# A change to a kernel

A Trainium2 kernel in raw Bass. Each change is traced through the code before it is run; then its result is given, and at the end why.

## The inputs

From the reference program:

~~~python
kernel_name = 'mk_flamingo_gated_d2_seqx_r8_daa9d4'
~~~

The reference program's inputs, by name, type and shape:

~~~text
x: float32 [16, 64, 256]
ctx_2048: float32 [16, 64, 256]
g_xattn: float32 [2]
g_ffn: float32 [2]
L0_xattn_ln_w: float32 [256]
L0_xattn_ln_b: float32 [256]
L0_xattn_wq: float32 [2048, 256]
L0_xattn_wq_scale: float32 []
L0_xattn_q_in_scale: float32 [256]
L0_xattn_wqx: float32 [2048, 256]
L0_xattn_wqx_scale: float32 []
L0_xattn_qx_in_scale: float32 [256]
L0_xattn_wk: float32 [1024, 256]
L0_xattn_wk_scale: float32 []
L0_xattn_k_in_scale: float32 [256]
L0_xattn_wv: float32 [1024, 256]
L0_xattn_wv_scale: float32 []
L0_xattn_v_in_scale: float32 [256]
L0_xattn_w_kv_x: float32 [2048, 256]
L0_xattn_qln_w: float32 [128]
L0_xattn_qln_b: float32 [128]
L0_xattn_kln_w: float32 [128]
L0_xattn_kln_b: float32 [128]
L0_xattn_qxln_w: float32 [128]
L0_xattn_qxln_b: float32 [128]
L0_xattn_kxln_w: float32 [128]
L0_xattn_kxln_b: float32 [128]
L0_xattn_wproj: float32 [256, 4096]
L0_xattn_proj_w_scale: float32 []
L0_xattn_proj_in_scale: float32 []
L0_xattn_proj_smooth: float32 [4096]
L0_ffn_router_w: float32 [32, 256]
L0_ffn_w_gate: float32 [32, 256, 96]
L0_ffn_w_up: float32 [32, 256, 96]
L0_ffn_w_down: float32 [32, 96, 256]
L1_xattn_gamma: float32 []
L1_ffn_gate_W_packed: int32 [2048, 128]
L1_ffn_gate_scales: float32 [2048, 8]
L1_ffn_up_W_packed: int32 [2048, 128]
L1_ffn_up_scales: float32 [2048, 8]
L1_ffn_down_W_packed: int32 [256, 1024]
L1_ffn_down_scales: float32 [256, 64]
~~~

## The kernel

This version passes the check below. Parts that the changes do not touch are left out, as marked.

~~~python
from contextlib import ExitStack
import numpy as np
import concourse.bass as bass
from concourse import mybir
ALU = mybir.AluOpType
ACT = mybir.ActivationFunctionType
AX = mybir.AxisListType
F32 = mybir.dt.float32
F32R = mybir.dt.float32r
BF16 = mybir.dt.bfloat16
U16 = mybir.dt.uint16
FP8 = mybir.dt.float8e4
I32 = mybir.dt.int32
P = 128
BATCH, SEQ, HID = 16, 64, 256
TOKENS = BATCH * SEQ
# ... lines 17 to 30 left out
def keep_busy(nc, k, bank, count):
    for _ in range(count):
        nc.tensor.matmul(k.ps[:, bank, :].rearrange("p (r n) -> p r n", r=4), k.ident[:],
                         k.ident[:].unsqueeze(1).broadcast_to([P, 4, P]), start=True, stop=True)
# ... lines 35 to 63 left out
def gated_attention(nc, k, a):
    x, ident, vec, ps = k.x, k.ident, k.vec, k.ps
    with ExitStack() as st:
# ... lines 67 to 91 left out
        qT = sb("qT", [P, 2, BATCH, HPG, SEQ], F32)
# ... lines 93 to 116 left out
        PROJ, S_BANK, PT_BANK, CAT_BANK = 0, 4, 5, 6
# ... lines 118 to 131 left out
        def _(sp):
# ... lines 133 to 151 left out
        def _(pe):
            mm = nc.tensor.matmul
            def project(h, i):
# ... lines 155 to 164 left out
                for bank, col, width, kind, wcol in ((0, 0, 256, 0, 0), (0, 256, 256, 1, 256), (1, 0, 128, 2, 512),
# ... lines 166 to 171 left out
                    for j, (c, left, w) in enumerate(steps):
                        last = mm(ps[:, first + bank, col:col + width], left[:, c, tokens], w[:, c, wcol:wcol + width],
                                  start=(j == 0), stop=(j == len(steps) - 1))
                last.then_inc(s["proj_ready"], 1)
            def turn_tile(h, i):
                n, bank = 4 * h + i, PROJ + 2 * (i % 2)
                pe.wait_ge(s["normed"], n + 1)
                for j in range(4):
                    last = nc.tensor.transpose(ps[:, bank, j * P:j * P + P], qn[:, i % 2, j, :], ident[:])
                last.then_inc(s["tq_ready"], 1)
                for j in range(2):
                    last = nc.tensor.transpose(ps[:, bank + 1, j * P:j * P + P], qn[:, i % 2, 4 + j, :], ident[:])
                last.then_inc(s["tk_ready"], 1)
            def scores(u, r):
# ... lines 186 to 192 left out
                for b in range(8):
                    batch = 8 * (u % 2) + b
                    for head in range(HPG):
                        last = mm(ps[SEQ * head:SEQ * head + SEQ, S_BANK, b * SEQ:b * SEQ + SEQ], qT[:, r, batch, head, :],
# ... lines 197 to 206 left out
            def values(u, r):
# ... lines 208 to 212 left out
                elif u < LAST:
# ... lines 214 to 217 left out
                for pair in range(4):
                    for b in range(2):
                        rows = slice(64 * b, 64 * b + 64)
                        last = mm(ps[:, cat_bank(u, r) + b, pair * P:pair * P + P], v_rows[rows, u % 3, pair, col:col + HD],
# ... lines 222 to 224 left out
            def outputs(u):
                pe.wait_ge(s["catq_ready"], 2 * u + 2)
                pe.wait_ge(s["wp_lo_done"], u // 2 + 1)
                for j in range(2):
                    for q in range(2):
                        t = 2 * j + q
                        steps = [(f, w) for f in range(2 * HPG) for w in (wp_hi, wp_lo)]
                        for n, (f, w) in enumerate(steps):
                            last = mm(ps[:, out_bank(u) + j, q * HID:q * HID + HID],
# ... lines 234 to 236 left out
            def last_outputs(r):
# ... lines 238 to 242 left out
                for t in range(4):
                    steps = [(h, w) for h in range(HPG) for w in (wp_hi, wp_lo)]
                    for n, (h, w) in enumerate(steps):
                        last = mm(ps[:, LAST_BANKS[t], 0:HID], catq_of(LAST)[:, r, h, t * P:t * P + P], w[:, HPG * r + h, :],
# ... lines 247 to 302 left out
        def _(act):
# ... lines 304 to 315 left out
            def squares(h, i):
# ... lines 317 to 321 left out
                for j in range(6):
                    bank = PROJ + 2 * (i % 2) + j // 4
                    last = nc.scalar.activation(square[:, i % 2, j, :], ps[:, bank, (j % 4) * P:(j % 4) * P + P], ACT.Square,
# ... lines 325 to 443 left out
        def _(pool):
# ... lines 445 to 487 left out
        def _(dve):
# ... lines 489 to 525 left out
            def normalise(h, i):
                n, bank = 4 * h + i, PROJ + 2 * (i % 2)
# ... lines 528 to 530 left out
                nc.vector.tensor_tensor(qn[:, i % 2, 0:4, :], ps[:, bank, :].rearrange("p (h d) -> p h d", h=4),
                                        rstd[:, i % 2, 0:4].unsqueeze(2).broadcast_to([P, 4, HD]), ALU.mult)
                dve.wait_ge(s["v_copied"], n + 1)
                nc.vector.tensor_tensor(qn[:, i % 2, 4:6, :], ps[:, bank + 1, 0:256].rearrange("p (h d) -> p h d", h=2),
# ... lines 535 to 577 left out
            def add_to_rows(first, count):
                rows = x[:, first:first + count, :].rearrange("p t o -> p (t o)")
                nc.vector.scalar_tensor_tensor(rows, acc[:, first:first + count, :].rearrange("p t o -> p (t o)"), out_scale[:, 0:1],
# ... lines 581 to 623 left out
                if ahead and h % 2 == 1:
                    weights_low(g + 1, 0)
                if is_unit(h - 2):
                    quantise(h - 2, 1)
                if is_unit(h - 1):
                    shift(h - 1, 1)
                if here:
                    normalise(h, 2)
                if is_unit(h - 2):
                    add_outputs(h - 2, 0)
                if here:
                    normalise(h, 3)
                if is_unit(h - 2):
                    add_outputs(h - 2, 1)
                if here:
                    queries(h, 2)
                if ahead and h % 2 == 1:
                    weights_low(g + 1, 1)
                if ahead and h % 2 == 0:
                    sum_weights(g + 1, 1)
                    centre_weights(g + 1, 1)
                if h % 2 == 1 and h < LAST:
                    output_weights_low(g)
                if is_unit(h - 1) and h < LAST:
                    totals(h - 1, 1)
                if h == 0:
                    quantise_rows(3)
                if is_unit(h - 1) and h < LAST:
                    quantise(h - 1, 0)
            row_stats(nc, dve, x, stats, mv, s["stats_done"], 0, ready=lambda n: (s[f"x_in{n // 4}"], 16))
            dve.wait_ge(s["v_in"], 16)
            nc.vector.reciprocal(r_in[:], vec[:, V_IN:V_IN + 8]).then_inc(s["params_ready"], 1)
            nc.vector.reciprocal(r_smooth[:], vec[:, V_SMOOTH:V_SMOOTH + 2 * HEADS].rearrange("p (a h) -> p a h", a=2)
                                 ).then_inc(s["params_ready"], 1)
            for t in range(4):
                nc.vector.tensor_scalar(w_scale[:, CH * t:CH * t + CH], vec[:, V_IN + CH * t:V_IN + CH * t + CH],
                                        vec[:, S_WQ + t:S_WQ + t + 1], None, ALU.mult).then_inc(s["params_ready"], 1)
            row_scale(nc, dve, x, h_rows, mv, row_std, s["row_std_done"], 1, s["row_normed"])
            for c in range(CH):
                sum_weights(0, c)
                centre_weights(0, c)
            quantise_rows(0)
            for c in range(CH):
                weights_low(0, c)
            for c in range(CH):
                dve.wait_ge(s["c_high"], c + 1)
                nc.vector.tensor_tensor(ctx_lo[:, c, :], ctx_in[:, c, :], ctx_hi[:, c, :].bitcast(F32), ALU.subtract
                                        ).then_inc(s["c_low"], 1)
            quantise_rows(1)
            dve.wait_ge(s["acc_zeroed"], 1)
            for h in range(UNITS):
                step(h)
            tail()
class TurnedNorm:
    def __init__(self, nc, k, st, name, interleaved):
        sb = lambda n, shape, dt: st.enter_context(nc.sbuf_tensor(name + n, shape, dt))
        sem = lambda n: st.enter_context(nc.semaphore(name + n))
        self.nc, self.k, self.interleaved = nc, k, interleaved
        self.h = sb("h", [P, TILES, HID], F32)
        self.stats = sb("stats", [P, TILES, 6], F32)
        self.mv = sb("mv", [P, TILES, 2], F32)
        self.rstd = sb("rstd", [P, TILES], F32)
        self.stats_done, self.rstd_step, self.normed, self.turned, self.high, self.low = [
            sem(n) for n in ("stats_done", "rstd_step", "row_normed", "rows_turned", "h_high", "h_low")]
    def vector_stats(self, dve, halves=(0, 1)):
        row_stats(self.nc, dve, self.k.x, self.stats, self.mv, self.stats_done, 0, halves=halves)
    def gpsimd(self, pool, halves=(0, 1)):
        row_rstd(self.nc, pool, self.mv, self.rstd, self.k.half_neg, self.stats_done, 0, self.rstd_step, 0, halves)
    def vector_rows(self, dve, halves=(0, 1)):
        row_scale(self.nc, dve, self.k.x, self.h, self.mv, self.rstd, self.rstd_step, 0, self.normed, halves)
    def vector_low(self, dve):
        nc, k = self.nc, self.k
        for j in range(2 * CH):
            half, c = divmod(j, CH)
            cols = slice(half * 512, half * 512 + 512)
            dve.wait_ge(self.high, j + 1)
            nc.vector.tensor_tensor(k.hT_lo[:, c, cols], k.ps[:, j, :], k.hT_hi[:, c, cols].bitcast(F32), ALU.subtract
                                    ).then_inc(self.low, 1)
    def tensor(self, pe):
        nc, k = self.nc, self.k
# ... lines 704 to 710 stand in the diff
                src = rows.rearrange("p (j c) -> p c j", c=CH)[:, c, :] if self.interleaved else rows[:, c * P:c * P + P]
                last = nc.tensor.transpose(k.ps[:, j, t * P:t * P + P], src, k.ident[:])
            last.then_inc(self.turned, 1)
    def scalar(self, act):
        nc, k = self.nc, self.k
        for j in range(2 * CH):
            half, c = divmod(j, CH)
            act.wait_ge(self.turned, j + 1)
            nc.scalar.copy(k.hT_hi[:, c, half * 512:half * 512 + 512], k.ps[:, j, :]).then_inc(self.high, 1)
C_HEADS, C_DIM, C_PARTS = 8, 8, 4
C_ROWS = C_DIM * C_PARTS
C_GROUP = P // C_ROWS
class Context:
    def __init__(self, nc, k, a, st):
        sb = lambda n, shape, dt: st.enter_context(nc.sbuf_tensor("context_" + n, shape, dt))
        self.nc, self.k, self.a = nc, k, a
        self.rows = sb("rows", [P, TILES, HID], F32)
        self.split = sb("split", [P, BATCH, HID], F32R)
        self.turned = sb("turned", [P, CH, TOKENS], F32)
        self.spread_in = sb("spread_in", [P, 4, P], F32)
        self.minus_in = sb("minus_in", [P, 2, P], F32)
        self.spread = sb("spread", [P, 4, P], F32R)
        self.minus = sb("minus", [P, 2, P], F32R)
        self.mx = sb("mx", [P, CH, P], F32)
        self.vmask = sb("vmask", [P, 2, CH, C_HEADS, C_ROWS], F32)
        self.gain = sb("gain", [P, 1], F32)
        self.gain_ready = st.enter_context(nc.semaphore("context_gain_ready"))
        self.values_scaled = st.enter_context(nc.semaphore("context_values_scaled"))
        self.rows_in, self.spread_arrived, self.minus_arrived, self.turned_in, self.high, self.zeroed = [
            st.enter_context(nc.semaphore("context_" + n))
            for n in ("rows_in", "spread_arrived", "minus_arrived", "turned_in", "high", "zeroed")]
    def sync(self, sp):
        a = self.a
        sp.dma_start(self.rows[:], a["ctx"].rearrange("b s d -> (b s) d").rearrange("(n p) d -> p n d", p=P)).then_inc(self.rows_in, 16)
        sp.dma_start(self.spread_in[:], a["spread"]).then_inc(self.spread_arrived, 16)
        sp.dma_start(self.minus_in[:], a["minus"]).then_inc(self.minus_arrived, 16)
        sp.dma_start(self.turned[:], a["ctxT"]).then_inc(self.turned_in, 16)
    def scalar(self, act, par):
        act.wait_ge(self.rows_in, 16)
        split_high(self.nc.scalar.copy, self.split, self.rows, 0, TILES, self.high, (par,))
    def scalar_constants(self, act):
        act.wait_ge(self.spread_arrived, 16)
        self.nc.scalar.copy(self.spread[:], self.spread_in[:])
        act.wait_ge(self.minus_arrived, 16)
        self.nc.scalar.copy(self.minus[:], self.minus_in[:])
    def vector(self, dve, par):
        dve.wait_ge(self.high, par + 1)
        split_low(self.nc, self.split, self.rows, 0, TILES, None, (par,))
    def vector_gain(self, dve):
        k = self.k
        self.nc.vector.tensor_scalar(self.gain[:], k.vec[:, S_GAMMA:S_GAMMA + 1], k.gain[:, 1:2], None, ALU.mult).then_inc(self.gain_ready, 1)
    def scalar_values(self, act):
        act.wait_ge(self.turned_in, 16)
        act.wait_ge(self.gain_ready, 1)
        flat = self.turned[:].rearrange("p c t -> p (c t)")
        self.nc.scalar.activation(flat, flat, ACT.Copy, scale=self.gain[:, 0:1]).then_inc(self.values_scaled, 1)
    def gpsimd(self, pool):
        nc = self.nc
        nc.gpsimd.memset(self.vmask[:], 0.0).then_inc(self.zeroed, 1)
        nc.gpsimd.memset(self.mx[:], 0.0)
        pool.wait_ge(self.zeroed, 1)
        for par in range(2):
            for head in range(C_HEADS):
                col = 2 * C_DIM + head // 2 % 2
                nc.gpsimd.memset(self.vmask[:, par, :, head, col:col + 1], 1.0)
def split_high(copy, split, rows, first, last, done, pars=(0, 1)):
    for par in pars:
        dst = split[0:64].rearrange("p (n b) f -> p n b f", b=2)[:, first:last, par]
        copy(dst, rows[64 * par:64 * par + 64, first:last]).then_inc(done, 1)
def split_low(nc, split, rows, first, last, done, pars=(0, 1)):
    for par in pars:
        pairs = split[:].rearrange("p (n b) f -> p n b f", b=2)[:, first:last, par]
        low = nc.vector.tensor_tensor(pairs[64:128], rows[64 * par:64 * par + 64, first:last], pairs[0:64].bitcast(F32), ALU.subtract)
        if done is not None:
            low.then_inc(done, 1)
class Router:
    def __init__(self, nc, k, a, st):
        sb = lambda n, shape, dt: st.enter_context(nc.sbuf_tensor("route_" + n, shape, dt))
        self.nc, self.k, self.a = nc, k, a
        E = EXPERTS
# ... lines 791 to 870 left out
class FourBitWeights:
    WALL = 6 * 2 * P
    def __init__(self, nc, k, a, st):
# ... lines 874 to 876 left out
        self.w_hi = sb("w_hi", [P, 2, self.WALL], F32R)
# ... lines 878 to 880 left out
        self.spread = sb("spread", [P, 3, HID], U16)
# ... lines 882 to 884 left out
        self.s = {n: st.enter_context(nc.semaphore("ffn_" + n))
                  for n in ("w_in0", "w_in1", "unpack", "w_ready", "w_hi_done", "w_lo_done")}
# ... lines 887 to 892 left out
    def unpack(self, dve, j, b, step, free):
        nc, s, base = self.nc, self.s, 4 * (2 * j + b)
        if step == 0:
# ... lines 896 to 899 left out
            nc.vector.scalar_tensor_tensor(self.spread[:], c, 4, c, ALU.logical_shift_left, ALU.bitwise_or).then_inc(s["unpack"], 1)
        elif step == 1:
            dve.wait_ge(s["unpack"], base + 1)
            nc.vector.tensor_scalar(self.mag[:], self.spread[:], 2, 0x1C1C, ALU.logical_shift_left, ALU.bitwise_and).then_inc(s["unpack"], 1)
        elif step == 2:
            dve.wait_ge(s["unpack"], base + 1)
            nc.vector.tensor_scalar(self.sign[:], self.spread[:], 4, 0x8080, ALU.logical_shift_left, ALU.bitwise_and).then_inc(s["unpack"], 1)
        elif step == 3:
# ... lines 908 to 935 left out
    def scalar_ahead(self, act):
        act.wait_ge(self.s["w_ready"], 2)
        act.wait_ge(self.s["w_hi_done"], 1)
        self.nc.scalar.copy(self.w_hi[:, 1, :], self.w_all[:, 1, :]).then_inc(self.s["w_hi_done"], 1)
    def gpsimd_high(self, pool, pieces):
        if 0 in pieces:
            pool.wait_ge(self.s["w_ready"], 1)
        for n in pieces:
            cols = slice(n * LOW_PIECE, n * LOW_PIECE + LOW_PIECE)
            last = self.nc.gpsimd.tensor_copy(self.w_hi[:, 0, cols], self.w_all[:, 0, cols])
        if self.WALL // LOW_PIECE - 1 in pieces:
            last.then_inc(self.s["w_hi_done"], 1)
    def gpsimd_low(self, pool, pieces):
        pool.wait_ge(self.s["w_hi_done"], 1)
        for n in pieces:
            cols = slice(n * LOW_PIECE, n * LOW_PIECE + LOW_PIECE)
            last = self.nc.gpsimd.tensor_tensor(self.w_lo[:, 0, cols], self.w_all[:, 0, cols], self.w_hi[:, 0, cols].bitcast(F32),
                                                ALU.subtract)
        if self.WALL // LOW_PIECE - 1 in pieces:
            last.then_inc(self.s["w_lo_done"], 1)
    def gpsimd_ahead(self, pool):
        self.turn.gpsimd(pool, halves=(0,))
def gated_mlp(nc, k, a, name, moe, gain):
    NBLK = 3 if moe else 2
    STEPS = 8
    WG, WD = NBLK * P, NBLK * HID
    WALL = 2 * CH * WG + WD
    ps, x, ident = k.ps, k.x, k.ident
    func = ACT.Silu if moe else ACT.Gelu_apprx_tanh
    G_BANK, U_BANK, R_BANK, OUT = 0, 1, 2, 4
    with ExitStack() as st:
        sb = lambda n, shape, dt: st.enter_context(nc.sbuf_tensor(name + n, shape, dt))
        sem = lambda n: st.enter_context(nc.semaphore(name + n))
        if moe:
            w_all = sb("w_all", [P, 2, WALL], F32)
            w_hi = sb("w_hi", [P, 2, WALL], F32R)
            w_lo = sb("w_lo", [P, 2, WALL], F32R)
            pick = sb("pick", [3 * EXPERTS, 2, NBLK * P], BF16)
        else:
            w_all, w_hi, w_lo = k.ffn.w_all, k.ffn.w_hi, k.ffn.w_lo
        zero = sb("zero", [P, 512], BF16)
        act_g = sb("act_g", [P, 2, 512], F32)
        inner = sb("inner", [P, 2, 512], F32)
        in_hi = sb("in_hi", [P, 2, 512], F32R)
        in_lo = sb("in_lo", [P, 2, 512], F32R)
        outT = sb("outT", [P, CH, TOKENS], F32)
        turn = TurnedNorm(nc, k, st, name, interleaved=False) if moe else k.ffn.turn
        router = Router(nc, k, a, st) if moe else None
        s = {n: sem(n) for n in ("pick_in0", "pick_in1", "zeroed", "g_ready", "act_done", "u_ready",
                                 "gated", "r_ready", "inner_done", "in_hi_done", "in_lo_done", "d_done", "out_copied", "turned", "x_updated", "stored")}
        s.update({n: sem(n) for n in ("w_in0", "w_in1", "w_hi_done", "w_lo_done")} if moe else k.ffn.s)
        block = st.enter_context(nc.Block())
        used = "gated" if moe else "inner_done"
        @block.sync
        def _(sp):
            def load(j, b, free):
                if free:
                    sp.wait_ge(s["w_lo_done" if moe else "w_ready"], 2 * j + b - 1)
                if moe:
                    sp.dma_start(w_all[:, b, :], a["experts"][2 * j + b]).then_inc(s[f"w_in{b}"], 16)
                    if free:
                        sp.wait_ge(s["r_ready"], 2 * NBLK * (2 * j + b - 1))
                    sp.dma_start(pick[:, b, :], a["pick"][2 * j + b]).then_inc(s[f"pick_in{b}"], 16)
                else:
                    k.ffn.load(sp, j, b)
            if moe:
                router.sync(sp)
                load(0, 0, False)
                load(0, 1, False)
                k.context.sync(sp)
            with sp.Fori(1, STEPS // 2) as j:
                load(j, 0, True)
                load(j, 1, True)
            if not moe:
                out_rows = k.out.rearrange("b s d -> (b s) d").rearrange("(n p) d -> p n d", p=P)
                for q in range(TILES // 2):
                    sp.wait_ge(s["x_updated"], q + 1)
                    sp.dma_start(out_rows[:, 2 * q:2 * q + 2, :], x[:, 2 * q:2 * q + 2, :]).then_inc(s["stored"], 16)
                sp.wait_ge(s["stored"], 16 * (TILES // 2))
        @block.gpsimd
        def _(pool):
            nc.gpsimd.memset(zero[:], 0.0).then_inc(s["zeroed"], 1)
            def low(j, b, free):
                pool.wait_ge(s["w_hi_done"], 2 * j + b + 1)
                for piece in range(0, WALL, LOW_PIECE):
                    cols = slice(piece, piece + LOW_PIECE)
                    last = nc.gpsimd.tensor_tensor(w_lo[:, b, cols], w_all[:, b, cols], w_hi[:, b, cols].bitcast(F32), ALU.subtract)
                last.then_inc(s["w_lo_done"], 1)
            if moe:
                turn.gpsimd(pool)
                low(0, 0, False)
                low(0, 1, False)
                k.context.gpsimd(pool)
            else:
                turn.gpsimd(pool, halves=(1,))
                low(0, 1, False)
            with pool.Fori(1, STEPS // 2) as j:
                low(j, 0, True)
                low(j, 1, True)
# ... lines 1035 to 1041 stand in the diff
                mm(ps[:, OUT + o, :], zero[:, 0:P], zero[:], start=True, stop=False, skip_group_check=True)
            def half_block(j, b, blk, half, first=False):
                v = 2 * NBLK * (2 * j + b) + 2 * blk + half
                tokens = slice(half * 512, half * 512 + 512)
                if blk == 0 and half == 0:
                    pe.wait_ge(s["w_lo_done"], 2 * j + b + 1)
                for sem_free, sem_ready, bank, base in (("act_done", "g_ready", G_BANK, 0), (used, "u_ready", U_BANK, CH * WG)):
                    if not first:
                        pe.wait_ge(s[sem_free], v)
                    steps = [(c, w, h) for c in range(CH) for w, h in ((w_hi, k.hT_hi), (w_lo, k.hT_hi), (w_hi, k.hT_lo))]
                    for n, (c, w, h) in enumerate(steps):
                        col = base + c * WG + blk * P
                        last = mm(ps[:, bank, :], w[:, b, col:col + P], h[:, c, tokens], start=(n == 0), stop=(n == len(steps) - 1))
                    last.then_inc(s[sem_ready], 1)
                if moe:
                    if blk == 0 and half == 0:
                        pe.wait_ge(s[f"pick_in{b}"], 16 * (j + 1))
                    if first:
                        router.tensor_turn(pe)
                        pe.wait_ge(router.rw_copied, 1)
                    else:
                        pe.wait_ge(s["inner_done"], v)
                    mm(ps[:, R_BANK, :], pick[:, b, blk * P:blk * P + P], k.rwT[:, tokens], start=True, stop=True
                       ).then_inc(s["r_ready"], 1)
            def down(j, b, blk, half):
                v = 2 * NBLK * (2 * j + b) + 2 * blk + half
                pe.wait_ge(s["in_lo_done"], v + 1)
                for o in range(CH):
                    for w, h in ((w_hi, in_hi), (w_lo, in_hi), (w_hi, in_lo)):
                        col = 2 * CH * WG + blk * HID + o * P
                        last = mm(ps[:, OUT + 2 * o + half, :], w[:, b, col:col + P], h[:, half, :],
                                  start=False, stop=False, skip_group_check=True)
                last.then_inc(s["d_done"], 1)
            def steps(j, first):
                for b in range(2):
                    for blk in range(NBLK):
                        for half in range(2):
                            n = (b * NBLK + blk) * 2 + half
                            half_block(j, b, blk, half, first=first and n == 0)
                            if n > 0:
                                down(j, (n - 1) // (2 * NBLK), (n - 1) // 2 % NBLK, (n - 1) % 2)
                            elif not first:
                                down(j - 1, 1, NBLK - 1, 1)
            pe.wait_ge(turn.low, 2 * CH)
            if moe:
                router.tensor_logits(pe)
            steps(0, True)
            with pe.Fori(1, STEPS // 2) as j:
                steps(j, False)
            down(STEPS // 2 - 1, 1, NBLK - 1, 1)
            for j in range(2 * CH):
                half, o = divmod(j, CH)
                pe.wait_ge(s["out_copied"], j + 1)
                for t in range(4 * half, 4 * half + 4):
                    bank = t // 2
                    last = nc.tensor.transpose(ps[:, bank, (t % 2) * HID + o * P:(t % 2) * HID + o * P + P],
                                               outT[:, o, t * P:t * P + P], ident[:])
                    if o == CH - 1 and t % 2:
                        last.then_inc(s["turned"], 1)
        @block.scalar
        def _(act):
            def high(j, b, free):
                if moe:
                    act.wait_ge(s[f"w_in{b}"], 16 * (j + 1))
                else:
                    act.wait_ge(s["w_ready"], 2 * j + b + 1)
                if free:
                    act.wait_ge(s["d_done"], 2 * NBLK * (2 * j + b - 1))
                nc.scalar.copy(w_hi[:, b, :], w_all[:, b, :]).then_inc(s["w_hi_done"], 1)
            def unit(j, b, blk, half, first):
                v = 2 * NBLK * (2 * j + b) + 2 * blk + half
                act.wait_ge(s["g_ready"], v + 1)
                if not first:
                    act.wait_ge(s[used], v - 1)
                nc.scalar.activation(act_g[:, half, :], ps[:, G_BANK, :], func).then_inc(s["act_done"], 1)
            def inner_high(j, b, blk, half, first):
                v = 2 * NBLK * (2 * j + b) + 2 * blk + half
                act.wait_ge(s["inner_done"], v + 1)
                if not first:
                    act.wait_ge(s["d_done"], v - 1)
                nc.scalar.copy(in_hi[:, half, :], inner[:, half, :]).then_inc(s["in_hi_done"], 1)
            def steps(j, first):
                for b in range(2):
                    for blk in range(NBLK):
                        for half in range(2):
# ... lines 1127 to 1129 left out
                            elif not first:
                                inner_high(j - 1, 1, NBLK - 1, 1, False)
                            unit(j, b, blk, half, first and n < 2)
                            if moe and first and n == 0:
                                router.scalar_copy(act)
                            if n == 1 and (moe or not first):
                                high(j, 1, not first)
                            if moe and first and n in (2, 4):
                                k.context.scalar(act, n // 2 - 1)
                            if moe and first and n == 6:
                                k.context.scalar_constants(act)
                            if moe and first and n == 8:
# ... lines 1142 to 1144 left out
            if moe:
# ... lines 1146 to 1162 left out
        def _(dve):
            def unit(j, b, blk, half, first):
# ... lines 1165 to 1169 left out
                if moe:
# ... lines 1171 to 1179 left out
            def steps(j, first):
                for b in range(2):
                    for blk in range(NBLK):
                        for half in range(2):
                            n = (b * NBLK + blk) * 2 + half
                            unit(j, b, blk, half, first and n < 2)
                            if moe and first and n in (4, 8):
                                k.context.vector(dve, n // 4 - 1)
                            if not moe and not (isinstance(j, int) and j == STEPS // 2 - 1) and n % (2 * NBLK) > 0:
                                for step in range(2 * (n % (2 * NBLK)) - 2, 2 * (n % (2 * NBLK))):
                                    k.ffn.unpack(dve, j + 1, b, step, True)
            if moe:
# ... lines 1192 to 1197 left out
            else:
                k.ffn.vector_last_stats(dve)
# ... lines 1200 to 1210 left out
def mixture_of_experts(nc, k, a):
    k.context_stack = ExitStack()
    k.context = Context(nc, k, a, k.context_stack)
    with ExitStack() as st:
# ... lines 1215 to 1218 left out
        gated_mlp(nc, k, a, "moe_", moe=True, gain=2)
def nvfp4_mlp(nc, k, a):
    with ExitStack() as st:
# ... lines 1222 to 1224 left out
        gated_mlp(nc, k, a, "ffn_", moe=False, gain=3)
    k.late_stack.close()
    k.context_stack.close()
def channel_attention(nc, k, a):
    x, ident, vec, ps = k.x, k.ident, k.vec, k.ps
    k.late_stack = ExitStack()
    k.ffn = FourBitWeights(nc, k, a, k.late_stack)
    with ExitStack() as st:
# ... lines 1233 to 1238 left out
        split = sb("split", [P, BATCH, HID], F32R)
        c_split, cT = k.context.split, k.context.turned
        spread, minus, mx, vmask = k.context.spread, k.context.minus, k.context.mx, k.context.vmask
# ... lines 1242 to 1246 left out
        weighed = sb("weighed", [P, HID], F32)
        part = sb("part", [P, HID], F32)
        s = {n: sem(n) for n in ("stats_done", "rstd_step", "row_normed", "h_high", "rest_high", "h_low", "rest_low",
                                 "a_ready", "a_taken", "b_ready", "b_taken", "pv_done", "values_set",
                                 "out_taken", "inverted", "scaled", "turned_back", "weighed")}
        A_BANK, B_BANK, OUT_BANK = 0, 4, 7
        PAIRS = C_HEADS // 2
        FIRST_TILES = 2
        block = st.enter_context(nc.Block())
        def a_use(b, what):
            return (PAIRS + 1) * b + what
        TURN = PAIRS
        b_use = {}
        for b, group in ((0, 0), (0, 1), (1, 0), (1, 1)):
            b_use["rows", b, group] = len(b_use)
        for b in range(BATCH):
            for kind, what in (("rows", 0), ("head", 0), ("head", 1), ("head", 2), ("head", 3), ("head", 4), ("head", 5),
                               ("rows", 1), ("head", 6), ("head", 7)):
                if kind == "head":
                    b_use[kind, b, what] = len(b_use)
                elif b + 2 < BATCH:
                    b_use[kind, b + 2, what] = len(b_use)
        def cut(head):
            group, j = divmod(head, C_GROUP)
            return group, slice(C_ROWS * j, C_ROWS * j + C_ROWS)
        def scale_rows(engine, b, t):
            to, rows = slice(64 * (b % 2), 64 * (b % 2) + 64), slice(64 * t, 64 * t + 64)
            dst = weighed[to, :].rearrange("p (b r t d) -> p t b r d", r=2, t=2, d=C_DIM)[:, t]
            src = turned[rows, b % 2].rearrange("p (b h r d) -> p h b r d", h=2, r=2, d=C_DIM)[:, 0]
            return engine.tensor_tensor(dst, src, inv[rows, b % 2].unsqueeze(3).broadcast_to([64, HID // 32, 2, C_DIM]), ALU.mult)
        @block.sync
        def _(sp):
            k.ffn.load(sp, 0, 0)
            k.ffn.load(sp, 0, 1)
        @block.tensor
        def _(pe):
            mm = nc.tensor.matmul
            def replicate(b, group):
                n = b_use["rows", b, group]
                if n >= 3:
                    pe.wait_ge(s["b_taken"], n - 2)
                if 2 <= b < 2 * FIRST_TILES and group == 0:
                    pe.wait_ge(s["h_low"], b // 2 * 2 + 2)
                elif b >= 2 * FIRST_TILES and group == 0 and b % 4 == 0:
                    pe.wait_ge(s["rest_low"], b // 2)
                for which, src in enumerate((split, c_split)):
                    last = mm(ps[:, B_BANK + n % 3, which * HID:which * HID + HID], spread[:, 2 * group + which, :], src[:, b, :],
                              start=True, stop=True)
                last.then_inc(s["b_ready"], 1)
            def row_scores(b, pair):
                n = a_use(b, pair)
                if pair % 2 == 0:
                    pe.wait_ge(s["b_taken"], b_use["rows", b, pair // 2] + 1)
                if n >= 2:
                    pe.wait_ge(s["a_taken"], n - 1)
                for qt in range(CH):
                    for e in range(2):
                        group, rows = cut(2 * pair + e)
                        last = mm(ps[:, A_BANK + 2 * (n % 2) + e, qt * HID:qt * HID + HID], qk_rows[rows, b % 3, group, 0, qt * P:qt * P + P],
                                  qk_rows[rows, b % 3, group, 1, :], start=True, stop=True)
                last.then_inc(s["a_ready"], 1)
            def turn_maxima(b):
                n = a_use(b, TURN)
                pe.wait_ge(s["a_taken"], n)
                for qt in range(CH):
                    last = nc.tensor.transpose(ps[:, A_BANK + 2 * (n % 2), qt * P:qt * P + P], mx[:, qt, :], ident[:])
                last.then_inc(s["a_ready"], 1)
            def column_scores(b, pair):
                n = b_use["head", b, 2 * pair]
                if pair == 0:
                    pe.wait_ge(s["a_taken"], a_use(b, TURN) + 1)
                for e in range(2):
                    pe.wait_ge(s["b_taken"], n + e - 2)
                    group, rows = cut(2 * pair + e)
                    mm(ps[:, B_BANK + (n + e) % 3, :].rearrange("p (c n) -> p c n", c=CH), minus[rows, group, :],
                       mT[rows, b % 2, :].unsqueeze(1).broadcast_to([C_ROWS, CH, HID]), start=True, stop=False)
                for c in range(CH):
                    for e in range(2):
                        group, rows = cut(2 * pair + e)
                        last = mm(ps[:, B_BANK + (n + e) % 3, c * HID:c * HID + HID], qk_rows[rows, b % 3, group, 1, c * P:c * P + P],
                                  qk_rows[rows, b % 3, group, 0, :], start=False, stop=(c == CH - 1))
                        if c == CH - 1:
                            last.then_inc(s["b_ready"], 1)
            def spare(count):
                for _ in range(count):
                    mm(ps[:, OUT_BANK, HID:2 * HID], spread[:, 0, :], c_split[:, 0, :], start=False, stop=False, skip_group_check=True)
            def weigh(b, turn):
                pe.wait_ge(s["b_taken"], b_use["head", b, 4 * turn + 3] + 1)
                if turn == 0:
                    pe.wait_ge(s["values_set"], b + 1)
                    if b > 0:
                        pe.wait_ge(s["out_taken"], b)
                for c in range(CH):
                    for quarter in range(4):
                        t, e = divmod(quarter, 2)
                        last = mm(ps[32 * quarter:32 * quarter + 32, OUT_BANK, 0:HID], vmask[:, b % 2, c, 2 * turn + t + 4 * e, :],
                                  probs[:, 4 * turn + quarter, c * HID:c * HID + HID],
                                  start=(turn == 0 and c == 0), stop=(turn == 1 and c == CH - 1))
                last.then_inc(s["pv_done"], 1)
            keep_busy(nc, k, OUT_BANK, 8)
            pe.wait_ge(s["h_low"], 2)
            replicate(0, 0)
            replicate(0, 1)
            row_scores(0, 0)
            replicate(1, 0)
            row_scores(0, 1)
            replicate(1, 1)
            for pair in range(2, PAIRS):
                row_scores(0, pair)
                spare(5)
            turn_maxima(0)
            row_scores(1, 0)
            for b in range(BATCH):
                if b + 2 < BATCH:
                    replicate(b + 2, 0)
                if b + 1 < BATCH:
                    row_scores(b + 1, 1)
                column_scores(b, 0)
                if b > 0:
                    weigh(b - 1, 1)
                else:
                    spare(4)
                if b + 1 < BATCH:
# ... lines 1370 to 1378 stand in the diff
                if b + 2 < BATCH:
                    replicate(b + 2, 1)
                weigh(b, 0)
                if b == 0:
                    spare(6)
                column_scores(b, 3)
                if b + 1 < BATCH:
# ... lines 1386 to 1392 stand in the diff
                n = b_use["rows", b, group]
                act.wait_ge(s["b_ready"], n + 1)
                nc.scalar.copy(qk_rows[:, b % 3, group].rearrange("p w n -> p (w n)"), ps[:, B_BANK + n % 3, :]).then_inc(s["b_taken"], 1)
            def exponent(b, head):
                n = b_use["head", b, head]
                act.wait_ge(s["b_ready"], n + 1)
                if b > 0 and head % 4 == 0:
                    act.wait_ge(s["pv_done"], 2 * (b - 1) + head // 4 + 1)
                nc.scalar.activation(probs[:, head, :], ps[:, B_BANK + n % 3, :], ACT.Exp, scale=float(C_DIM) ** -0.5
                                     ).then_inc(s["b_taken"], 1)
            for t in range(FIRST_TILES):
                act.wait_ge(s["row_normed"], t + 1)
                split_high(nc.scalar.copy, split, h, t, t + 1, s["h_high"])
            for b in range(2):
                for group in range(2):
                    take_rows(b, group)
            for b in range(BATCH):
                if b + 2 < BATCH:
                    take_rows(b + 2, 0)
                for head in range(6):
                    exponent(b, head)
                if b + 2 < BATCH:
                    take_rows(b + 2, 1)
                for head in range(6, C_HEADS):
                    exponent(b, head)
            k.ffn.scalar_ahead(act)
        @block.gpsimd
        def _(pool):
            def values(b):
                if b >= 2:
                    pool.wait_ge(s["pv_done"], 2 * (b - 1))
                flat = vmask[:, b % 2].rearrange("p c h m -> p c (h m)")
                for head in range(C_HEADS):
                    col = head * C_ROWS + head // 2 % 2 * C_DIM
                    src = cT[:, :, 64 * b + head * C_DIM:64 * b + head * C_DIM + C_DIM]
                    last = nc.gpsimd.tensor_copy(flat[:, :, col:col + C_DIM], src)
                last.then_inc(s["values_set"], 1)
            def scale_values(b):
                pool.wait_ge(s["inverted"], b + 1)
                pool.wait_ge(s["values_set"], min(b + 3, BATCH))
                if b >= 2:
                    pool.wait_ge(s["turned_back"], b // 2)
                for t in range(2):
                    scale_rows(nc.gpsimd, b, t).then_inc(s["scaled"], 1)
                    pool.wait_ge(s["scaled"], 2 * b + t + 1)
            def add_values(i):
                pool.wait_ge(s["turned_back"], i + 1)
                nc.gpsimd.tensor_tensor(x[:, i, :], x[:, i, :], part[:], ALU.add).then_inc(s["weighed"], 1)
                pool.wait_ge(s["weighed"], i + 1)
            row_rstd(nc, pool, mv, rstd, k.half_neg, s["stats_done"], 0, s["rstd_step"], 0)
            pool.wait_ge(k.context.values_scaled, 1)
            values(0)
            values(1)
            pool.wait_ge(s["row_normed"], TILES)
            for par in range(2):
                pool.wait_ge(*((s["values_set"], 2) if par == 0 else (s["rest_high"], 1)))
                dst = split[0:64].rearrange("p (n b) f -> p n b f", b=2)[:, FIRST_TILES:TILES, par]
                nc.gpsimd.tensor_copy(dst, h[64 * par:64 * par + 64, FIRST_TILES:TILES]).then_inc(s["rest_high"], 1)
            pool.wait_ge(s["rest_high"], 2)
            for b in range(2, BATCH):
                values(b)
                if b > 2 and b % 2 == 0:
                    add_values(b // 2 - 2)
                scale_values(b - 2)
                if 9 <= b <= 10:
                    k.ffn.gpsimd_high(pool, range(2 * (b - 9), 2 * (b - 9) + 2))
                if 11 <= b <= 12:
                    k.ffn.gpsimd_low(pool, range(2 * (b - 11), 2 * (b - 11) + 2))
            add_values(TILES - 2)
            scale_values(BATCH - 2)
            k.ffn.gpsimd_ahead(pool)
        @block.vector
        def _(dve):
            def maxima(b, pair):
                n = a_use(b, pair)
                dve.wait_ge(s["a_ready"], n + 1)
                group, j = divmod(2 * pair, C_GROUP)
                dst = mx[:].rearrange("p q (j r) -> p j q r", j=C_GROUP)[:, j:j + 2, :, group]
                bank = A_BANK + 2 * (n % 2)
                nc.vector.tensor_reduce(dst, ps[:, bank:bank + 2, :].rearrange("p e (q l) -> p e q l", q=CH), AX.X, ALU.max
                                        ).then_inc(s["a_taken"], 1)
            def take_maxima(b):
                n = a_use(b, TURN)
                dve.wait_ge(s["a_ready"], n + 1)
                nc.vector.tensor_copy(mT[:, b % 2], ps[:, A_BANK + 2 * (n % 2), 0:HID]).then_inc(s["a_taken"], 1)
            def turn_values(b):
# ... lines 1479 to 1481 left out
                nc.vector.transpose(turned[:, b % 2], ps[:, OUT_BANK, 0:HID]).then_inc(s["out_taken"], 1)
# ... lines 1483 to 1507 left out
            for b in range(BATCH):
                if b + 1 < BATCH:
# ... lines 1510 to 1512 left out
                if b + 1 < BATCH:
                    maxima(b + 1, 2)
                if b == BATCH - 1:
                    k.ffn.vector_stats_ahead(dve, s["weighed"])
                if b > 0:
                    turn_values(b - 1)
                if b + 1 < BATCH:
# ... lines 1520 to 1525 left out
                elif b < 15:
                    k.ffn.unpack(dve, 0, (b - 3) // 6, (b - 3) % 6, False)
                if b + 1 < BATCH:
                    take_maxima(b + 1)
                if b + 2 < BATCH:
                    maxima(b + 2, 0)
            k.ffn.vector_ahead(dve, s["weighed"])
            turn_values(BATCH - 1)
            invert(BATCH - 1)
            last_scale(BATCH - 1)
# ... lines 1536 to 1548 left out
        k.ps = ctx.enter_context(nc.psum_tensor("ps", [P, 8, 512], F32))
# ... lines 1550 to 1563 left out
def lay_out(inputs):
# ... lines 1565 to 1574 left out
    spread = np.zeros((P, 2, 2, P), np.float32)
    for group in range(2):
        for which, low in enumerate((product % 2, product // 2)):
            source = 64 * low + (2 * group + head // 2 + C_GROUP * (head % 2)) * C_DIM + channel
            spread[source, group, which, row] = 1.0
    arrays["spread"] = spread.reshape(P, 4, P)
# ... lines 1581 to 1600 left out
def kernel(**inputs):
# ... lines 1602 to 1606 left out
    out = nc.dram_tensor("out_0", (BATCH, SEQ, HID), F32, kind="ExternalOutput").ap()
# ... lines 1608 to 1610 left out
~~~

## The check

Each version is built for the chip and then run in the instruction-level simulator with its race detector on. The run must end, and the outputs must be finite and agree with the reference within bounds. A version can fail by a data race, a semaphore race, a deadlock, NaN or inf, wrong values, a read of memory that it has not written, or a refusal by the build. The simulator fills memory that was never written with NaN and refuses most reads of bytes that still belong to an earlier tile.

## Change 1, to the kernel above

~~~diff
--- before.py
+++ after.py
@@ -704,7 +704,9 @@
         for j in range(2 * CH):
             half, c = divmod(j, CH)
             if self.interleaved and j == CH:
-                keep_busy(nc, k, 7, 2)
+                pe.wait_ge(k.ffn.s["w_hi_done"], 1)
+                for _ in range(7):
+                    nc.tensor.matmul(k.ps[:, 7, :], k.ffn.w_hi[:, 0, 0:P], k.ffn.w_hi[:, 0, 0:512], start=True, stop=True)
             pe.wait_ge(self.normed, 4 * half + 4)
             for t in range(4):
                 rows = self.h[:, half * 4 + t, :]
@@ -1035,7 +1037,8 @@
         @block.tensor
         def _(pe):
             mm = nc.tensor.matmul
-            keep_busy(nc, k, G_BANK, 5 if moe else 2)
+            if moe:
+                keep_busy(nc, k, G_BANK, 5)
             turn.tensor(pe)
             pe.wait_ge(s["zeroed"], 1)
             for o in range(2 * CH):
@@ -1370,9 +1373,13 @@
                     row_scores(b + 1, 2)
                 if b == 0:
                     spare(4)
+                elif b >= BATCH - 2:
+                    spare(3)
                 column_scores(b, 1)
                 if b == 0:
                     spare(4)
+                elif b >= BATCH - 2:
+                    spare(3)
                 if b + 1 < BATCH:
                     row_scores(b + 1, 3)
                 column_scores(b, 2)
@@ -1386,7 +1393,9 @@
                     turn_maxima(b + 1)
                 if b + 2 < BATCH:
                     row_scores(b + 2, 0)
+            spare(6)
             weigh(BATCH - 1, 1)
+            spare(12)
         @block.scalar
         def _(act):
             def take_rows(b, group):
~~~

### Trace

**1. The hunks.**
- Hunk 1, `TurnedNorm.tensor`: at `j == CH` with `interleaved`, two `keep_busy` matmuls on bank 7 become `pe.wait_ge(k.ffn.s["w_hi_done"], 1)` plus seven matmuls from `k.ffn.w_hi[:, 0, ...]` into bank 7.
- Hunk 2, `gated_mlp` tensor stream: `keep_busy(nc, k, G_BANK, ...)` on bank 0 now runs only for `moe`. The two matmuls of the other case go.
- Hunk 3, `channel_attention` tensor stream: for b = 14 and 15, `spare(3)` before and after `column_scores(b, 1)`. Each writes bank 7, columns 256 to 511.
- Hunk 4, same stream: `spare(6)` before `weigh(BATCH - 1, 1)` and `spare(12)` after it, same bank.

**2. Hunk 1, operands.** `w_hi` is `[P, 2, self.WALL]` in F32R with WALL = 6\*2\*128 = 1536. The stationary slice 0:128 and the moving slice 0:512 are in bounds. The output is 512 fp32 columns, 2 KiB, exactly one bank. Both operands share one dtype and lie in SBUF; the output is PSUM fp32. These are legal for TensorE. The name `k.ffn` is only evaluated when `self.interleaved` is true. The mixture's turn is built with `interleaved=False`, so it never reaches `k.ffn` before that exists. This closes.

**3. Hunk 1, does the wait end, and who wrote the bytes?** `gpsimd_high` is called at b = 9 with pieces 0, 1 and at b = 10 with pieces 2, 3. If WALL // LOW_PIECE is 4, the last call increments `w_hi_done` to 1; the LOW_PIECE definition is left out, but the passing `gpsimd_low` and `scalar_ahead` both wait for that 1. `scalar_ahead` then raises it to 2 after its own wait for 1. So value 1 can only come from the GpSimd increment, and no later increment can stand in for it. All of this is in the attention block, before the MLP block that calls `turn.tensor(pe)`. The wait is already met on arrival: no deadlock and no ambiguous increment.

**4. Hunk 1, does anything overwrite `w_hi[:, 0]` during the reads?** The next writer of slot 0 is `high(j, 0, True)` for j = 1, behind `act.wait_ge(s["d_done"], 2 * NBLK * (2 * j + b - 1))` = 4. `d_done` is incremented by `down` matmuls, issued after these seven. The Trainium skill says matmuls start and complete in program order, so the write is ordered after the reads. Closed.

**5. Hunk 1, bank 7 in the MLP.** `turn.tensor` transposes into `ps[:, j, ...]`, banks 0 to 3. Bank 7 is next written by the zero matmul `ps[:, OUT + o, :]` for o = 3 with `start=True`, on the same engine, which overwrites the warm-up values. Nobody reads bank 7 before that. The warm-up values cannot reach a result.

**6. Hunk 2.** The removed matmuls carried no wait and no increment, and bank 0 is written with `start=True` afterwards. A matmul group there overwrites its own columns. Nothing depended on them.

**7. Hunks 3 and 4, accumulation bits.** `spare` uses `start=False`, so it clears no bits. It writes columns 256 to 511, while `weigh` uses 0 to 255. Does the `start=True` of `weigh(b, 0)` harm it? That clears the bits of the bank in the written quadrant, so a later `spare` merely overwrites its own junk. Does `spare` harm a weigh group left open? It sets bits only in its own columns. In `spare(6)` between `weigh(15, 0)` and `weigh(15, 1)` the partial sums in 0:256 keep their bits. Values are safe. `spread` and `c_split` are filled long before, in the mixture block, and are finite.

**8. Hunks 3 and 4, the other user of bank 7.** DVE reads it: `nc.vector.transpose(turned[:, b % 2], ps[:, OUT_BANK, 0:HID]).then_inc(s["out_taken"], 1)`, all four quadrants. The Trainium skill on PSUM says that two engines in the same bank and 32-partition quadrant at once raise an error, even at disjoint columns, and that the guard must be by bank. So the question is what orders each `spare` against this read.

**9. The existing spares.** They run in the prologue and at b = 0. The first transpose, `turn_values(0)`, is reached by DVE only in its b = 1 trip. It consumes batch 0's output, which needs `weigh(0, 1)`, issued in PE's b = 1 trip after every b = 0 spare. The lines 1479 to 1481 that hold its wait are left out, but the data dependence has to be there. All old spares therefore precede the first DVE read. That explains their restriction to b = 0.

**10. Trip b = 14.** PE issues `column_scores(14, 0)`, then `weigh(13, 1)`, which raises `pv_done` to 28. Then come `row_scores(15, 2)`, `spare(3)`, `column_scores(14, 1)`, `spare(3)`, `row_scores(15, 3)`. DVE after `maxima(15, 2)` runs `turn_values(13)`, reading bank 7 and raising `out_taken` to 14. The only PE wait for it is `pe.wait_ge(s["out_taken"], b)` = 14 in `weigh(14, 0)`, issued after both spares. Might another wait cover it? `row_scores(15, 2)` has n = 5\*15+2 = 77 and waits `a_taken` >= 76, met before `maxima(15, 2)` and so before the transpose. `column_scores` waits `b_taken`, which ACT increments. Neither orders the spares after `turn_values(13)`. `maxima(15, 2)` is released by `row_scores(15, 2)`, immediately before the first spare, so the transpose can fall on the second set.

**11. Trip b = 15.** `weigh(14, 1)` makes `pv_done` 30. The row-score branches are skipped, so `spare(3)`, `column_scores(15, 1)` and `spare(3)` follow. DVE's `turn_values(14)` raises `out_taken` to 15, waited for on PE only in `weigh(15, 0)`. The spares are unordered with it.

**12. After the loop.** `spare(6)` follows `weigh(15, 0)`, which waited for `out_taken` >= 15, and `turn_values(15)` still needs `weigh(15, 1)`. So these six are safe. `weigh(15, 1)` makes `pv_done` 32, and `spare(12)` comes directly behind it with no wait. That increment is what makes batch 15 ready for `turn_values(BATCH - 1)`. DVE reads columns 0:256 of bank 7 while nothing holds PE off columns 256:512. `vector_ahead` may delay DVE, but it supplies no order. This is a second missing edge.

**13. Does disjointness of columns close it?** By bytes there is no overlap: 0:256 against 256:512. By bank there is. Elsewhere the printed code is consistent with guarding by bank: `normalise` waits `v_copied` before reading `ps[:, bank + 1, 0:256]`, and A and B banks are released whole through `a_taken` and `b_taken`. That is suggestive, not proof of the detector's granularity.

**14. Forecast.** Hunks 1 and 2 close on `w_hi_done`, on the slot 0 `d_done` wait and on the zero matmuls. The values stay right. The fault met first is the unordered write by `spare(3)` at b = 14 against the DVE transpose of bank 7, repeated at b = 15 and by `spare(12)`. A PSUM bank conflict is forecast; the version would pass only if the check compares bytes or the accesses happen not to be counted together.

Verdict before the run: it fails with a data race (chance of passing: 27 in 100).

### Result

The version failed with a data race.

~~~text
PsumBankConflict: PSUM bank conflict (core 0): DVE READ(ps) and the earlier PE WRITE(ps) both use PSUM bank 7, partitions 0-31, and nothing orders them: the earlier instruction is PE instruction #5155 and engine DVE is only synchronized with PE instructions through #5143.
Prior Instruction I-9963 :  PE Matmult out=[dt.float32@ps_set+3840:[[4096, 128], [1, 256]]] in=[dt.float32r@context_split_set:[[4096, 128], [1, 256]], dt.float32r@context_spread_set:[[512, 128], [1, 128]]] start_tensor_calc=False stop_tensor_calc=False tile_size=(128, 128) tile_position=(0, 0) 
Current Instruction I-11054 : DVE StreamTranspose wait:S[ca_scaled]>=24 out=[dt.float32@ca_turned_set+256:[[512, 128], [1, 256]]] in=[dt.float32@ps_set+3584:[[4096, 128], [1, 256]]]  update:S[ca_out_taken]++1
~~~

## Trying a fix

Step 10 found this: columns 256 to 511 of bank 7 are the second `spare(3)` at b = 14, PE #5155. DVE's transpose knows PE only through #5143, the end of `row_scores(15, 2)`. Steps 11 and 12 name the same slip at b = 15 and in `spare(12)`.

~~~diff
--- before.py
+++ after.py
@@ -1331,7 +1331,11 @@
                         if c == CH - 1:
                             last.then_inc(s["b_ready"], 1)
-            def spare(count):
+            def spare(count, bank=OUT_BANK):
                 for _ in range(count):
-                    mm(ps[:, OUT_BANK, HID:2 * HID], spread[:, 0, :], c_split[:, 0, :], start=False, stop=False, skip_group_check=True)
+                    mm(ps[:, bank, HID:2 * HID], spread[:, 0, :], c_split[:, 0, :], start=False, stop=False, skip_group_check=True)
+            def spare_before(b, head):
+                n = b_use["head", b, head]
+                pe.wait_ge(s["b_taken"], n - 2)
+                spare(3, B_BANK + n % 3)
             def weigh(b, turn):
                 pe.wait_ge(s["b_taken"], b_use["head", b, 4 * turn + 3] + 1)
@@ -1375,10 +1379,10 @@
                     spare(4)
                 elif b >= BATCH - 2:
-                    spare(3)
+                    spare_before(b, 2)
                 column_scores(b, 1)
                 if b == 0:
                     spare(4)
                 elif b >= BATCH - 2:
-                    spare(3)
+                    spare_before(b, 4)
                 if b + 1 < BATCH:
                     row_scores(b + 1, 3)
@@ -1396,5 +1400,5 @@
             spare(6)
             weigh(BATCH - 1, 1)
-            spare(12)
+            spare(12, A_BANK)
         @block.scalar
         def _(act):
~~~

The late `spare(3)` pairs and `spare(12)` leave bank 7. Each `spare(3)` uses the B bank that the next column scores overwrite, after the same `b_taken` wait for its last ACT read. `spare(12)` uses bank 0, whose DVE reads ended before `a_taken` reached 80, awaited in `column_scores(15, 0)`. Waits come earlier only on ACT work already released, so deadlock is unlikely. Written-bit tracking in the borrowed banks and left-out lines are the remaining risk. Chance of passing: 88 in 100.

The patched version passed the check.

The run confirms that the check passes with both `spare(3)` pairs and `spare(12)` off bank 7; it was not run on a chip. The patch cures the fault and keeps all the filler matmuls. At b = 14 the second `spare(3)` and `row_scores(15, 3)` now wait for head 1's `b_taken`, an overlap given up. `spare(6)` stays in bank 7, where step 12 closes it. No run tested the b = 15 spares, `spare(12)` or hunks 1 and 2 alone.

## Why change 1 failed

The deciding rule is bank × quadrant: disjoint columns do not help. It comes from the message and from the Trainium skill's PSUM page. Before the change, the spares ended at b = 0, ahead of the first output that DVE turns, and each `weigh(b, 0)` after that waits for `out_taken`. On a chip an overlap raises `PSUM_COLLISION` and mostly returns wrong reads, so the harm is real.

The trace in hindsight. The forecast was right. Steps 8 and 10 decided it: the guard must be by bank, and `out_taken` >= 14 is waited for only after both b = 14 spares.

Step 13's doubt about the detector's granularity is settled: it counts bank and partitions, not bytes. Step 3 rested on the left-out `LOW_PIECE`; steps 9, 10 and 12 rested on the left-out waits of `turn_values`, of which the message now shows one. Step 9's reason for the b = 0 restriction was a guess.

The unordered `spare(3)` at b = 15 and `spare(12)` were not reached by the failing run; the patched version has neither on bank 7.

To carry over. When filler matmuls are added to a PSUM bank that another engine reads, look at each filler against each read of that bank and quadrant. The filler is safe after a PE wait on the read's completion, or when it is ordered before the read, for instance by standing ahead of the PE increment that the reader waits for, as `spare(6)` does. Unused columns of the bank are not free space.
